# A change to a kernel

A Trainium2 kernel in raw Bass. Each change is traced through the code before it is run; then its result is given, and at the end why.

## The inputs

The reference program's inputs, by name, type and shape:

~~~text
x: float32 [1250, 768]
src: int32 [41250]
dst: int32 [41250]
L0_gnn_Wsrc: float32 [2, 768, 768]
L0_gnn_bsrc: float32 [2, 768]
L0_gnn_Wdst: float32 [2, 768, 768]
L0_gnn_bdst: float32 [2, 768]
L0_gnn_attn: float32 [2, 8, 96]
L0_gnn_ln_w: float32 [2, 768]
L0_gnn_ln_b: float32 [2, 768]
L0_gnn_on_w: float32 [768]
L0_gnn_on_b: float32 [768]
L0_mix_W_qkv: float32 [768, 2304]
L0_mix_b_qkv: float32 [2304]
L0_mix_W_out: float32 [768, 768]
L0_mix_b_out: float32 [768]
L0_ffn_in_weight: float32 [384, 768]
L0_ffn_in_bias: float32 [384]
L0_ffn_out_weight: float32 [384, 768]
~~~

## The kernel

This version passes the check below. Parts that the changes do not touch are left out, as marked.

~~~python
from contextlib import ExitStack, contextmanager
import concourse.bass as bass
from concourse import mybir
F32, BF16, I32 = mybir.dt.float32, mybir.dt.bfloat16, mybir.dt.int32
ALU, ACT, AX = mybir.AluOpType, mybir.ActivationFunctionType, mybir.AxisListType
P = 128
N, D, E = 1250, 768, 41250
LAYERS, H = 2, 8
HD = D // H
NT = -(-N // P)
FULL = N // P
LAST = N - FULL * P
# ... lines 13 to 15 left out
HW = HD + 1
QUAD = 4
# ... lines 18 to 20 left out
HH = H // HM
G = 4
ME = G * P
TILE_BITS = 7
UNROLL = 4
S = 32
# ... lines 27 to 30 left out
NM = -(-TILES // G)
# ... lines 32 to 34 left out
SPLIT = 3
SP_ROWS = SPLIT * S
THIRD, THIRD_BITS = 171, 9
BANK = 512
FAR = 1e30
# ... lines 40 to 44 left out
PAIRS = D // P
# ... lines 46 to 50 left out
class Link:
    def __init__(self, engine, sem, at=0):
        self.engine, self.sem, self.at = engine, sem, at
    def __call__(self, instruction):
        self.at = self.at + 1
        instruction.then_inc(self.sem, 1)
        self.engine.wait_ge(self.sem, self.at)
def allocator(nc, ctx):
    def sb(name, shape, dtype=F32):
        return ctx.enter_context(nc.sbuf_tensor(name, shape, dtype))
# ... lines 61 to 64 left out
        sems = [ctx.enter_context(nc.semaphore(name)) for name in names]
# ... lines 66 to 72 left out
    sems = [ctx.enter_context(nc.semaphore(name)) for name in names]
# ... lines 74 to 82 left out
    def __init__(self, sb, name, sems, count=NT):
# ... lines 84 to 90 left out
        self.stats_done, self.order, self.applied = sems
# ... lines 92 to 240 left out
        at = j * NM
# ... lines 242 to 251 left out
        ident=sb("ident", [P, P]),
        iota_p=sb("iota_p", [P, 1]),
        node_of=sb("node_of", [P, 1]),
        split_of=sb("split_of", [P, 1]),
        iota_row=sb("iota_row", [P, P]),
        nodes=sb("nodes", [P, NT, D]),
        head_mask=sb("head_mask", [P, H]),
# ... lines 259 to 263 left out
        block_of=sb("block_of", [1, NM * G], I32),
# ... lines 265 to 272 left out
        local_rows=dram("local_rows", [NM, G, P], BF16),
# ... lines 274 to 276 left out
        table=dram("table", [NT * P, TX]),
# ... lines 278 to 282 left out
SCANS = 4
# ... lines 284 to 286 left out
JOINED, ALONE = ((0, 1), (2, 3)), (4, 5)
LOOPS = (NM - TAIL) // UNROLL
# ... lines 289 to 291 left out
def places_of(nc, engine, places, m, macros, count=NS):
    return nc.values_load_multi_w_load_instructions(places[0:1, bass.ds(m * G, macros * G)], engines=(engine,), min_val=0, max_val=count - 1,
                                                    skip_runtime_bounds_check_because="a count of the blocks before the last one, or a spare one")[1]
def macro(i, k):
    return i * UNROLL + k, k % UNROLL, i + k // UNROLL
AT_SIGNALS = ("cleared", "index_ready", "index_seen", "place_ready", "turned_done", "bent", "heads_done", "scanned", "raised", "dropped",
              "turned_back", "weights_ready", "lined_ready", "spread_ready", "totalled", "added", "firsts", "merge_ready", "merged",
              "merge_seen", "joined")
def attend_signals(nc):
    return [nc.alloc_semaphore("at_" + s) for s in (*AT_SIGNALS, *(f"{s}{b}" for s in ("local_loaded", "flags_loaded", "gathered") for b in range(UNROLL)))]
class Ahead:
    def __init__(self, nc, sb):
# ... lines 304 to 309 stand in the diff
        self.pair_sign, self.sign_mask = sb("ah_pair_sign", [P, KC]), sb("ah_sign_mask", [P, KC, H])
def attend(layer, ahead, sums, table, local_rows, run_flags, src_index, dst_local, first_dst, still_first, block_of, sum_of,
           iota_row, split_of, ident, head_rows, quarter_mask, dst_rows, sems, nc, **_):
    with ExitStack() as ctx:
        def sb(name, shape, dtype=F32):
            return ctx.enter_context(nc.sbuf_tensor(f"{name}_{layer}", shape, dtype))
        def psum(name):
# ... lines 317 to 323 stand in the diff
        right, shifted = sb("at_right", [P, P]), sb("at_shifted", [P, P])
        rise, drop, first_max = sb("at_rise", [P, 1]), sb("at_drop", [P, G * HH]), sb("at_first_max", [P, 1])
# ... lines 326 to 328 left out
        spread = sb("at_spread", [P, G, H, S])
# ... lines 330 to 336 stand in the diff
        total = [psum(f"at_total{b}") for b in range(2)]
        (cleared, index_ready, index_seen, place_ready, turned_done, bent, heads_done, scanned, raised, dropped, turned_back, weights_ready,
         lined_ready, spread_ready, totalled, added, firsts, merge_ready, merged, merge_seen, joined) = sems[0:len(AT_SIGNALS)]
        local_loaded, flags_loaded, gathered = (
# ... lines 341 to 347 left out
        with nc.Block() as block:
            @block.sync
            def _(sp):
                def load_local(m, b):
                    sp.dma_start(place[b][:], local_rows[bass.ds(m, 1)].rearrange("o j e -> o (j e)").broadcast_to([SP_ROWS, ME])).then_inc(local_loaded[b], 16)
                def load_flags(m, b):
                    sp.dma_start(flags[b][:].rearrange("p k e -> p (k e)"),
                                 run_flags[bass.ds(m, 1)].rearrange("o j f -> (o j) f").unsqueeze(1).broadcast_to([G, S, 2 * P])).then_inc(flags_loaded[b], 16)
                def reload(m, b):
                    sp.wait_ge(turned_done, m * KC + KC)
                    load_local(m + UNROLL, b)
# ... lines 359 to 367 stand in the diff
                for m in range((LOOPS - 1) * UNROLL, NM - UNROLL):
                    reload(m, m % UNROLL)
# ... lines 370 to 413 left out
                def slot(turn, head, first=False, fresh=False):
                    if turn:
                        bend(turn[0], turn[1], 0, first)
                        bend(turn[0], turn[1], 1, first)
                    if head:
                        drops(head[0], head[1])
                        weights(head[0])
                    if turn:
                        bend(turn[0], turn[1], 2, first)
                        bend(turn[0], turn[1], 3, first)
                        bend(turn[0], turn[1], 4, first)
                    if head:
                        factors(head[0], head[1])
                    if turn:
                        bend(turn[0], turn[1], 5, first)
# ... lines 429 to 484 left out
                def slot(turn, head, message):
                    if turn:
                        at = places_of(nc, mybir.EngineType.PE, block_of, turn[0], 1)
                    if message:
                        for pair in range(2):
                            messages(message[0], message[1], pair)
                    if head:
                        sum_heads(head[0], head[1])
                    if turn:
                        for c in range(3):
                            turn_chunk(*turn, at, c)
                    if head:
                        turn_back(head[0])
                    if turn:
                        for c in range(3, 5):
                            turn_chunk(*turn, at, c)
                    if head:
                        sum_drops(head[0])
                    if turn:
                        turn_chunk(*turn, at, 5)
# ... lines 505 to 517 left out
            def _(dve):
                def build_place(m, b, round):
                    dve.wait_ge(local_loaded[b], 16 * (round + 1))
                    dve.tensor_scalar(place[b][:], place[b][:], split_of[0:SP_ROWS], None, ALU.is_equal).then_inc(place_ready, 1)
# ... lines 522 to 560 left out
                def slot(head, message, after=None, fresh=False, more=False):
                    if message:
                        at = places_of(nc, mybir.EngineType.DVE, sum_of, message[0], 1, NS + G - 1)
                    if head:
                        line_up(head[0], fresh)
                        join(head[0])
                    if message:
                        for j in range(G):
                            add_total(message[0], message[1], j, at)
                    if more:
                        copy_index(message[0] + UNROLL, message[1])
                    if head:
                        scan_left(*head)
                        scan_right(head[0], head[1])
                        shift(head[0])
                        first_maximum(head[0])
                    if after:
                        build_place(*after)
                    if head:
                        spread_out(head[0], head[1])
                dve.memset(heads[:, 0:P], 0.0).then_inc(cleared, 1)
                dve.memset(left[1][:], -FAR).then_inc(cleared, 1)
                dve.memset(first_max[:], -FAR).then_inc(cleared, 1)
# ... lines 584 to 591 stand in the diff
                    for b in range(UNROLL):
# ... lines 593 to 604 stand in the diff
                    if j == 1:
# ... lines 606 to 609 left out
                    step(dve.tensor_tensor(known[there], reached[there], cont[there], ALU.add))
# ... lines 611 to 629 stand in the diff
CUTS = [(at, min(CUT, NT * P - at)) for at in range(0, NT * P, CUT)]
assert CUT <= BANK
def load_and_mix(keep, x, src, dst, W_qkv, b_qkv, nodes_t, kv, wq, q_bias, wq_loaded, q_bias_loaded, nc, nodes, ident, iota_p, node_of, iota_row,
                 row_valid, head_mask, head_rows, quarter_mask, src_pad, dst_pad, unsorted, **_):
    with ExitStack() as ctx:
        sb = allocator(nc, ctx)
# ... lines 636 to 642 left out
        here, after, falls = sb("mx_here", [EP, ER]), sb("mx_after", [EP, ER]), sb("mx_falls", [EP, ER])
        count, ones = sb("mx_count", [EP, 1]), sb("mx_ones", [EP, P])
        shift = sb("mx_shift", [P, NT])
        turned = ctx.enter_context(nc.psum_tensor("mx_turned", [P, 2 * BANK], F32))
# ... lines 647 to 807 left out
                def tile(t):
                    b = t % 2
                    dve.wait_ge(key_done, t + 1)
                    step(dve.tensor_tensor(key[:].rearrange("p (s d) -> p s d", s=2), key_ps[:, :, 0:HALF],
                                           kv_bias[:, 0:D].rearrange("p (s d) -> p s d", s=2), ALU.add))
                    dve.sem_inc(key_taken, 1)
                    step(dve.tensor_scalar(key_low[:], key[:], 0.0, None, ALU.min))
                    dve.sem_inc(low_ready, 1)
                    dve.wait_ge(value_done, t + 1)
                    for half in range(2):
                        at = D + half * HALF
                        step(dve.tensor_tensor(value[b][:, half * 3:half * 3 + 3, 0:P],
                                               value_ps[:, half, 0:HALF].rearrange("p (a d) -> p a d", a=3),
                                               kv_bias[:, at:at + HALF].rearrange("p (a d) -> p a d", a=3), ALU.add))
                    dve.sem_inc(value_taken, 1)
                    dve.wait_ge(exp_done, t + 1)
                    step(dve.scalar_tensor_tensor(key_phi[b][:], key[:], 0.0, key_low[:], ALU.max, ALU.add))
                    if t == FULL:
                        step(dve.tensor_scalar(key_phi[b][:], key_phi[b][:], row_valid[:, t:t + 1], None, ALU.mult))
                    dve.sem_inc(kv_in, 1)
                    if t:
                        add_kv(t - 1)
# ... lines 830 to 850 left out
ROWS = 4
def mix_queries_out_and_index(keep, ahead, Wsrc, W_qkv, nodes_t, kv, wq, q_bias, wq_loaded, q_bias_loaded, out_loads, x, dst, w_out, out_bias, offset, out_loaded, mixed_t, x_mix, nc, ident, iota_p, node_of, split_of, iota_row, src_index,
                      dst_local, first_dst, still_first, block_of, sum_of, src_pad, dst_pad, local_rows, global_rows, run_flags, block_list, **_):
    with ExitStack() as ctx:
        sb = allocator(nc, ctx)
        room = sb("mx_room", [P, 6 * BANK])
# ... lines 857 to 863 stand in the diff
        start = sb("ix_start", [P, NS + 1])
        first = sb("ix_first", [P, NS + 1])
        split_i = sb("ix_split_i", [P, 1], I32)
        size, size_i, none = sb("ix_size", [P, NS]), sb("ix_size_i", [P, NS], I32), sb("ix_none", [P, NS])
# ... lines 868 to 878 left out
        row, same, near, diff = (sb("ix_" + s, [1, NM, G]) for s in ("row", "same", "near", "diff"))
        spare = sb("ix_spare", [1, G])
        runs = sb("ix_runs", [P, COLS, 2, P], BF16)
# ... lines 882 to 889 stand in the diff
        x_loaded, kept = (keep([f"mx3_{s}{b}" for b in range(ROWS)]) for s in ("x_loaded", "kept"))
        (order, before_made, dst_loaded, counted, summed, base_made, lists_made, stored, listed,
# ... lines 892 to 894 left out
        gathered = nc.alloc_semaphore("ix_gathered")
        with nc.Block() as block:
            @block.sync
            def _(sp):
                sp.dma_start(dst_i[:], dst.rearrange("(p e) -> p e", p=EP)).then_inc(dst_loaded, 16)
                for f in range(2, PAIRS):
                    sp.wait_ge(q_done, (f - 1) * CH)
                    sp.dma_start(wq[f % 2][:], W_qkv[:, f * P:(f + 1) * P].rearrange("(c p) n -> p c n", p=P)).then_inc(wq_loaded[f % 2], 16)
# ... lines 903 to 909 stand in the diff
                sp.wait_ge(before_made, 1)
# ... lines 911 to 928 left out
            def _(pool):
                pool.memset(before[:], -2.0).then_inc(before_made, 1)
                pool.wait_ge(base_made, 1)
                for c in range(COLS):
                    for k, pad in enumerate((src_pad, dst_pad)):
                        pool.indirect_dma_start(rows_i[:, c, k, :], None, pad.rearrange("(e o) -> e o", o=1),
# ... lines 935 to 944 stand in the diff
                    act.dma_start(x_mix[:, t * D:(t + 1) * D], total[b]).then_inc(kept[b], 16)
# ... lines 946 to 949 left out
                for b in range(ROWS):
# ... lines 951 to 961 stand in the diff
                    last.then_inc(done, 1)
                def query_products(k):
                    f, (at, size) = k // CH, CUTS[k % CH]
                    if k % CH == 0:
                        pe.wait_ge(wq_loaded[f % 2], 16 * (f // 2 + 1))
                    if k > 1:
                        pe.wait_ge(q_taken, k - 1)
                    for c in range(KC):
                        last = pe.matmul(q_ps[k % 2][:, 0:size], wq[f % 2][:, c, :], nodes_t[:, c, at:at + size], start=c == 0, stop=c == KC - 1)
                    last.then_inc(q_done, 1)
                def weigh(k):
                    f, size = k // CH, CUTS[k % CH][1]
                    pe.wait_ge(q_ready, k + 1)
                    if k > 1:
                        pe.wait_ge(out_taken, k - 1)
                    pe.matmul(num_ps[k % 2][:, 0:size], pair_kv[:, f, :], query[k % 2][:, 0:size], start=True, stop=True)
                    pe.matmul(den_ps[k % 2][:, 0:size], pair_sum[:, f, :], query[k % 2][:, 0:size], start=True, stop=True).then_inc(weighed, 1)
                query_products(0)
                pe.wait_ge(pair_ready, 4)
                for k in range(STEPS - 1):
# ... lines 982 to 995 stand in the diff
                    for k, what in enumerate((rows[:, c, 0, :], local[:, c, :])):
                        pe.transpose(ps[:, 1 + k, c * P:(c + 1) * P], what, ident[:]).then_inc(summed, 1)
# ... lines 998 to 1002 left out
                for j in range(G):
                    pe.matmul(ps[j * S:(j + 1) * S, 1, 0:NM], ones[0:1, 0:S], near[:, :, j], start=True, stop=True).then_inc(summed, 1)
                tile(9)
            @block.vector
            def _(dve):
# ... lines 1008 to 1016 stand in the diff
                    f, (at, size) = k // CH, CUTS[k % CH]
                    dve.wait_ge(weighed, k + 1)
# ... lines 1019 to 1022 left out
                def add_tile(t):
                    dve.wait_ge(x_loaded[t % ROWS], 16 * (t // ROWS + 1))
                    row = total[t % ROWS]
# ... lines 1026 to 1132 left out
                dve.wait_ge(zeroed, 2)
                for a in range(0, P, MIX_D):
                    own = slice(a, a + MIX_D)
# ... lines 1136 to 1141 stand in the diff
                    dve.wait_ge(q_exp, k + 1)
                    q_step(dve.tensor_tensor(query[k % 2][:, 0:CUTS[k % CH][1]], high[k % 2][:, 0:CUTS[k % CH][1]], low[k % 2][:, 0:CUTS[k % CH][1]], ALU.add))
                    dve.sem_inc(q_ready, 1)
# ... lines 1145 to 1177 left out
        sb = allocator(nc, ctx)
        nodes_t = turned_nodes(sums)
        kv = sb("mx_kv", [P, PAIRS, P + 1])
        wq, q_bias = [sb(f"mx_wq{b}", [P, KC, P]) for b in range(2)], sb("mx_q_bias", [P, PAIRS])
# ... lines 1182 to 1185 left out
        w_out, out_bias, offset = sb("mx_wo", [P, KC, D]), sb("mx_bo", [P, D]), sb("mx_offset", [P, D])
# ... lines 1187 to 1194 left out
        self.parts, self.kinds, self.width = parts, kinds, max(n for _, n in parts)
        self.total, self.centre = (sb(f"{name}_{s}", [P, kinds * NT]) for s in ("total", "centre"))
        shape = [P, len(parts) + kinds - 1, kinds * self.width]
        self.spread, self.rstd = sb(name + "_spread", shape), sb(name + "_rstd", shape)
# ... lines 1199 to 1216 left out
        low, high = here[0] * self.width, here[-1] * self.width + self.parts[turn - here[-1]][1]
        var, work, spread, rstd = self.var[:, low:high], self.work[:, low:high], self.spread[:, turn, low:high], self.rstd[:, turn, low:high]
# ... lines 1219 to 1226 left out
    def __init__(self, nc, sb, psum, name, layer, sums, nodes, ident, ln_w, ln_b, norms, spare_ps=None, spared=0):
        self.spare_ps, self.spared = spare_ps, spared
        self.norms, self.parts = norms, norms.parts
        self.layer, self.sums, self.nodes, self.ident, self.ln_w, self.ln_b = layer, sums, nodes, ident, ln_w, ln_b
        self.gain, self.offset = sb(name + "_gain", [P, D]), sb(name + "_offset", [P, D])
# ... lines 1232 to 1278 left out
    def add(self, dve, t):
        dve.wait_ge(self.exp_done, t + 1)
        dve.wait_ge(self.lifted, t + 1)
        dve.scalar_tensor_tensor(self.nodes[:, t, :], self.bent[t % 2][:], -1.0, self.nodes[:, t, :], ALU.add, ALU.add,
                                 accum_out=self.norms.total_of(t)).then_inc(self.settled, 1)
        dve.wait_ge(self.settled, t + 1)
        dve.tensor_scalar(self.norms.centre_of(t), self.norms.total_of(t), -1.0 / D, None, ALU.mult).then_inc(self.centred, 1)
# ... lines 1286 to 1297 left out
TURNS = len(TURN_PARTS)
# ... lines 1299 to 1305 stand in the diff
        name = f"pr{layer}"
        room = sums[:].rearrange("p s d -> p (s d)")[:, 0:KC * D]
        w_src, bias = ahead.w_src, [sb(f"{name}_b{s}", [P, D]) for s in range(2)]
        if layer:
            w_dst = room.rearrange("p (c n) -> p c n", c=KC)
            node_t = [sb(f"{name}_node_t{b}", [P, KC, P])[:] for b in range(2)]
# ... lines 1312 to 1316 left out
        parts = [sb(f"{name}_parts{b}", [P, SPLIT, D], BF16) for b in range(2)]
        turned = ctx.enter_context(nc.psum_tensor(name + "_turned", [P, 2 * BANK], F32))
        ps = [ctx.enter_context(nc.psum_tensor(f"{name}_ps{b}", [P, 2, BANK], F32)) for b in range(2)]
# ... lines 1320 to 1325 left out
        settle = Settle(nc, sb, moved_ps, f"se{layer}", layer - 1, sums, nodes, ident, ln_w, ln_b, RowNorms(sb, name + "_norms", TURN_PARTS, 1), ps[1], 3) if layer else None
        dst_row = settle.junk if layer else sb(name + "_dst_row", [P, D])
        attn_rows_loaded, attn_turned, ends_loaded, fresh, rest_cleared, sums_cleared = (nc.alloc_semaphore(f"{name}_{s}") for s in (
            "attn_rows_loaded", "attn_turned", "ends_loaded", "fresh", "rest_cleared", "sums_cleared"))
        MOVES = QS * 16
        held = KC * D if layer else NT * D
        flat = sums[:].rearrange("p s d -> p (s d)")
        def buffer(i):
            return node_t[i % len(node_t)]
        with nc.Block() as block:
            @block.gpsimd
            def _(pool):
# ... lines 1338 to 1343 left out
                for j in range(G):
                    quarter, first, last = slice(j * S, (j + 1) * S), 1 + j * NM * P, (j + 1) * NM * P
                    pool.dma_start(ahead.cont_b[quarter], run_flags[0:1, j, 0:1].broadcast_to([S, 1])).then_inc(ends_loaded, 16)
                    for k, at in enumerate((first, last)):
                        pool.dma_start(ahead.ends[quarter, k:k + 1], global_rows[at:at + 1].rearrange("(o e) -> o e", o=1).broadcast_to([S, 1])).then_inc(ends_loaded, 16)
                if settle:
                    pool.wait_ge(settle.moved, NT)
# ... lines 1351 to 1365 stand in the diff
                    sp.dma_start(into, w[layer].rearrange("(c p) n -> p c n", p=P)).then_inc(loaded, 16)
# ... lines 1367 to 1383 left out
                else:
# ... lines 1385 to 1392 stand in the diff
                for b in range(2):
# ... lines 1394 to 1396 left out
            def _(act):
# ... lines 1398 to 1411 stand in the diff
                if settle:
# ... lines 1413 to 1424 left out
                for t in range(NT):
# ... lines 1426 to 1432 stand in the diff
            def _(pe):
# ... lines 1434 to 1442 left out
                def product(i, w, between=None):
# ... lines 1444 to 1449 left out
                    for half in range(2):
                        if half and between:
                            between()
# ... lines 1453 to 1459 stand in the diff
                        for t in coming[1:2]:
                            turn_tile(t)
                        if turn + 1 == TURNS:
                            turn_tile(NT)
                        for t in moving[0:1]:
                            settle.move(pe, t)
# ... lines 1466 to 1488 left out
                    product(NT + t, w_dst)
# ... lines 1490 to 1501 stand in the diff
                    if t > 1:
                        dve.wait_ge(row_stored[t % 2], 16 * (t // 2))
                    add_bias(t, row, bias[0])
                    step(dve.tensor_tensor(prod[:], row[:, 0:D], attn_lin[:], ALU.mult))
# ... lines 1506 to 1518 stand in the diff
                    step(dve.tensor_scalar(size[:], turned_attn, -1.0, None, ALU.mult))
# ... lines 1520 to 1562 left out
                dve.wait_ge(fresh, 1)
                for b in range(UNROLL):
# ... lines 1565 to 1571 stand in the diff
    with ExitStack() as ctx:
        sb = allocator(nc, ctx)
# ... lines 1574 to 1578 left out
        bias = sb("fi_bias", [P, HC])
        shift = sb("fi_shift", [P, NT])
        junk = [sb(f"fi_junk{b}", [P, D]) for b in range(2)]
        node_t = [sb(f"fi_node_t{b}", [P, KC, P]) for b in range(2)]
        hidden = [sb(f"fi_hidden{b}", [P, HC, P]) for b in range(2)]
        turned = ctx.enter_context(nc.psum_tensor("fi_turned", [P, 2 * BANK], F32))
        hidden_ps = [ctx.enter_context(nc.psum_tensor(f"fi_hidden_ps{b}", [P, BANK], F32)) for b in range(2)]
        out_ps = ctx.enter_context(nc.psum_tensor("fi_out_ps", [P, 2, BANK], F32))
# ... lines 1587 to 1594 left out
        settle = Settle(nc, sb, moved_ps, "se", LAYERS - 1, sums, nodes, ident, ln_w, ln_b, norms, out_ps, NT - 2)
        SETTLED, SUMMED, SCALED = range(3)
# ... lines 1597 to 1599 left out
        with nc.Block() as block:
# ... lines 1601 to 1673 left out
            def _(pe):
# ... lines 1675 to 1690 left out
                def put_out(t):
                    pe.wait_ge(hidden_ready, HC * (t + 1))
                    for half in range(2):
                        if t:
                            pe.wait_ge(added, 2 * t + half - 1)
                        for c in range(HC):
                            last = pe.matmul(out_ps[:, half, 0:HALF], hidden[t % 2][:, c, :], w_out[:, c, half * HALF:(half + 1) * HALF],
                                             start=c == 0, stop=c == HC - 1)
                        last.then_inc(out_done, 1)
# ... lines 1700 to 1708 left out
                for turn in range(-2, TURNS):
# ... lines 1710 to 1714 left out
                            turn_weights()
# ... lines 1716 to 1730 stand in the diff
                put_out(NT - 1)
            @block.vector
            def _(dve):
# ... lines 1734 to 1746 left out
                def add(t):
                    dve.wait_ge(node_ready, t + 1)
                    for half in range(2):
                        row = y[:, t, half * HALF:(half + 1) * HALF]
                        dve.wait_ge(out_done, 2 * t + half + 1)
                        dve.tensor_tensor(row, out_ps[:, half, 0:HALF], row, ALU.add).then_inc(added, 1)
                def scale(turn):
# ... lines 1754 to 1760 left out
                    for t in tiles(turn - SCALED)[0:1]:
                        step(dve.tensor_tensor(shift[:, t:t + 2], norms.centre[:, SCALED * NT + t:SCALED * NT + t + 2],
                                               norms.rstd[:, turn, 2 * SCALED:2 * SCALED + 2], ALU.mult))
                        dve.sem_inc(scaled, 1)
                for turn in range(-2, TURNS):
# ... lines 1766 to 1771 stand in the diff
                        settle.close(dve, t, norms.total_of(t, SUMMED))
# ... lines 1773 to 1780 stand in the diff
                        dve.wait_ge(y_loaded[t // 2], 16)
# ... lines 1782 to 1798 left out
def program(nc, x, src, dst, Wsrc, bsrc, Wdst, bdst, attn, ln_w, ln_b, on_w, on_b, W_qkv, b_qkv, W_out, b_out,
            in_weight, in_bias, out_weight, out):
    with ExitStack() as ctx:
        k = persistent(nc, allocator(nc, ctx))
        sums = allocator(nc, ctx)("sums", [P, NS + G - 1, HH * HW])
        sems = attend_signals(nc)
        with ExitStack() as inner, ExitStack() as held:
            ahead, worn = Ahead(nc, allocator(nc, inner)), []
            mix(lambda names: kept_signals(nc, held, worn, names), ahead, sums, Wsrc, x, src, dst, W_qkv, b_qkv, W_out, b_out, on_b, k)
# ... lines 1808 to 1814 stand in the diff
        finish(on_w, in_weight, in_bias, out_weight, out, ln_w, ln_b, sums, **k)
# ... lines 1816 to 1834 left out
~~~

## The check

Each version is built for the chip and then run in the instruction-level simulator with its race detector on. The run must end, and the outputs must be finite and agree with the reference within bounds. A version can fail by a data race, a semaphore race, a deadlock, NaN or inf, wrong values, a read of memory that it has not written, or a refusal by the build. The simulator fills memory that was never written with NaN and refuses most reads of bytes that still belong to an earlier tile. The race detector takes semaphore waits and drains, with what follows from them, as order. Queue order serves between TensorE's matmuls and transposes, except in the row-tile case below; on another engine it does not order a compute instruction's write after an earlier compute instruction's read, whatever the distance. It also counts as data races, when nothing orders them, two engines on one PSUM bank and 32-partition quadrant, reads included; two matmuls from different row tiles of one tiling mode into one bank and quadrant; and two Pool instructions in which different Q7 cores both read or both write the same 16 partitions, the cores being counted from each operand's start partition. A wait on an engine's compute instruction covers its earlier compute instructions. Most reads of SBUF or PSUM bytes last written under another tensor's name are refused, padding included.

## Change 1, to the kernel above

~~~diff
--- before.py
+++ after.py
@@ -304,6 +304,7 @@
         self.room = sb("ah_room", [P, 2 * G * TX])
         self.w_src, self.w_loaded = self.room[:, 0:KC * D].rearrange("p (c n) -> p c n", c=KC), nc.alloc_semaphore("ah_w_loaded")
         self.rows = [self.room[:, b * G * TX:(b + 1) * G * TX].rearrange("p (j x) -> p j x", j=G) for b in range(2)]
+        self.place = [sb(f"ah_place{b}", [SP_ROWS, ME], BF16) for b in range(2)]
         self.index = [sb(f"ah_index{b}", [P, G], I32) for b in range(UNROLL)]
         self.attn_rows, self.attn_size, self.attn_sign = sb("ah_attn_rows", [KC, P]), sb("ah_attn_size", [P, KC]), sb("ah_attn_sign", [P, KC])
         self.cont_b, self.ends = sb("ah_cont_b", [P, 1], BF16), sb("ah_ends", [P, 2])
@@ -317,7 +318,7 @@
             return ctx.enter_context(nc.psum_tensor(f"{name}_{layer}", [P, BANK], F32))
         rows = [*ahead.rows, *(sb(f"at_rows{b}", [P, G, TX])[:] for b in range(2, UNROLL))]
         index, attn_size, pair_sign, sign_mask = ahead.index, ahead.attn_size, ahead.pair_sign, ahead.sign_mask
-        place = [sb(f"at_place{b}", [SP_ROWS, ME], BF16) for b in range(UNROLL)]
+        place = [*ahead.place, *(sb(f"at_place{b}", [SP_ROWS, ME], BF16) for b in range(2, UNROLL))]
         relu = [sb(f"at_relu{c}", [P, ME]) for c in range(KC)]
         flags = [sb(f"at_flags{b}", [P, 2, P], BF16) for b in range(UNROLL)]
         left = [sb(f"at_left{b}", [P, P]) for b in range(2)]
@@ -330,7 +331,7 @@
         reached, known, apart = sb("at_reached", [P, 1]), sb("at_known", [P, 1]), sb("at_apart", [P, 1])
         cont, single, cont_b, ends = sb("at_cont", [P, 1]), sb("at_single", [P, 1]), ahead.cont_b, ahead.ends
         gap, merge = sb("at_gap", [P, 2, G * HH]), sb("at_merge", [P, G, 2, HH])
-        scaled = [spread[:].rearrange("p j h d -> p (j h d)")[:, k * HW:(k + 1) * HW] for k in range(HH)]
+        scaled = [[spread[:].rearrange("p j h d -> p (j h d)")[:, (j * HH + k) * HW:(j * HH + k + 1) * HW] for k in range(HH)] for j in range(G - 1)]
         turned = [psum(f"at_turned{c}") for c in range(BANKS)]
         heads = psum("at_heads")
         back = psum("at_back")
@@ -359,9 +360,9 @@
                     sp.wait_ge(scanned, m * SCANS + (SCANS + 2))
                     load_flags(m + UNROLL, b)
                 for b in range(UNROLL):
-                    load_local(b, b)
-                for b in range(UNROLL):
                     load_flags(b, b)
+                    if b > 1:
+                        load_local(b, b)
                 with sp.Fori(0, LOOPS - 1) as i:
                     for b in range(UNROLL):
                         reload(i * UNROLL + b, b)
@@ -584,8 +585,11 @@
                 dve.wait_ge(cleared, 3)
                 dve.sem_inc(scanned, SCANS)
                 dve.sem_inc(raised, 1)
-                for m in range(2):
-                    build_place(*macro(0, m))
+                step = Link(dve, firsts)
+                step(dve.memset(known[:], 0.0))
+                step(dve.tensor_copy(cont[:], cont_b[:]))
+                step(dve.tensor_tensor(single[:], ends[:, 0:1], ends[:, 1:2], ALU.not_equal))
+                step(dve.tensor_scalar(single[:], single[:], -FAR, None, ALU.mult))
                 slot(None, None, macro(0, 2))
                 slot(macro(0, 0), None, None, fresh=True)
                 with dve.Fori(0, LOOPS) as i:
@@ -593,12 +597,7 @@
                         slot(macro(i, b + 1), macro(i, b), macro(i, b + 3), more=True)
                 slot(macro(LOOPS, 1), macro(LOOPS, 0))
                 slot(macro(LOOPS, 2), macro(LOOPS, 1))
-                slot(None, macro(LOOPS, 2))
-                step = Link(dve, firsts)
-                step(dve.memset(known[:], 0.0))
-                step(dve.tensor_copy(cont[:], cont_b[:]))
-                step(dve.tensor_tensor(single[:], ends[:, 0:1], ends[:, 1:2], ALU.not_equal))
-                step(dve.tensor_scalar(single[:], single[:], -FAR, None, ALU.mult))
+                dve.wait_ge(scanned, NM * SCANS + SCANS)
                 carry = left[(NM - 1) % 2]
                 for j in range(1, G):
                     here, there = slice((j - 1) * S, j * S), slice(j * S, (j + 1) * S)
@@ -611,19 +610,22 @@
                 step(dve.tensor_tensor(apart[:], known[:], first_max[:], ALU.subtract))
                 step(dve.tensor_scalar(gap[:].rearrange("p s k -> p (s k)"), quarter_mask[:].rearrange("p s k -> p (s k)"), apart[:], 0.0, ALU.mult, ALU.max))
                 dve.sem_inc(merge_ready, 1)
+                slot(None, macro(LOOPS, 2))
+                at = places_of(nc, mybir.EngineType.DVE, block_of, 0, 1)
                 dve.wait_ge(merge_seen, G - 1)
                 dve.wait_ge(added, NM * ADDS + ADDS)
-                at = places_of(nc, mybir.EngineType.DVE, block_of, 0, 1)
                 for j in range(1, G):
                     spare = sums[:, NS + j - 1, :].rearrange("p (k d) -> p k d", k=HH)
+                    for k in range(HH):
+                        dve.tensor_scalar(scaled[j - 1][k], spare[:, k], merge[:, j, 0, k:k + 1], None, ALU.mult).then_inc(firsts, 1)
+                step.at += HH * (G - 1)
+                for j in range(1, G):
                     into = sums[:, bass.ds(at[j], 1), :].rearrange("p o (k d) -> p (o k) d", k=HH)
+                    dve.wait_ge(firsts, step.at)
                     for k in range(HH):
-                        dve.tensor_scalar(scaled[k], spare[:, k], merge[:, j, 0, k:k + 1], None, ALU.mult).then_inc(firsts, 1)
-                    dve.wait_ge(firsts, step.at + HH)
-                    for k in range(HH):
-                        dve.scalar_tensor_tensor(into[:, k], into[:, k], merge[:, j, 1, k:k + 1], scaled[k], ALU.mult, ALU.add).then_inc(firsts, 1)
-                    step.at += 2 * HH
-                    dve.wait_ge(firsts, step.at)
+                        dve.scalar_tensor_tensor(into[:, k], into[:, k], merge[:, j, 1, k:k + 1], scaled[j - 1][k], ALU.mult, ALU.add).then_inc(firsts, 1)
+                    step.at += HH
+                dve.wait_ge(firsts, step.at)
 PARTS = ((0, 3), (3, 3), (6, 4))
 W_KV = 2 * D
 CUT = -(-NT * P // 3)
@@ -857,7 +859,7 @@
         total = [room[:, b * D:(b + 1) * D] for b in range(ROWS)]
         low, high, query = ([room[:, (2 * k + b) * BANK:(2 * k + b + 1) * BANK] for b in range(2)] for k in range(3))
         pair_kv, pair_sum = sb("mx_pair_kv", [P, PAIRS, P]), sb("mx_pair_sum", [P, PAIRS, P])
-        den = sb("mx_den", [P, BANK])
+        den, minus_bias = sb("mx_den", [P, BANK]), sb("mx_minus_bias", [P, PAIRS])
         before = sb("ix_before", [1, 1])
         dst_i, dst_f, junk = sb("ix_dst_i", [EP, ER], I32), sb("ix_dst_f", [EP, ER]), sb("ix_junk", [EP, ER])
         count, ones = sb("ix_count", [EP, NS]), sb("ix_ones", [EP, P])
@@ -882,8 +884,8 @@
         banks = ctx.enter_context(nc.psum_tensor("mx_banks", [P, 8, BANK], F32))
         q_ps, num_ps, den_ps = ([banks[:, 2 * k + b, :] for b in range(2)] for k in range(3))
         out_ps, ps = [banks[:, 6:8, :], banks[:, 0:2, :]], banks[:, 2:5, :]
-        zeroed, pair_ready, q_done, q_low, q_exp, q_ready, weighed, q_taken, out_taken, q_order = keep(["mx2_" + s for s in (
-            "zeroed", "pair_ready", "q_done", "q_low", "q_exp", "q_ready", "weighed", "q_taken", "out_taken", "order")])
+        zeroed, pair_ready, q_done, q_low, q_exp, q_ready, weighed, q_taken, out_taken, q_order, bias_turned = keep(["mx2_" + s for s in (
+            "zeroed", "pair_ready", "q_done", "q_low", "q_exp", "q_ready", "weighed", "q_taken", "out_taken", "order", "bias_turned")])
         CH = len(CUTS)
         STEPS = PAIRS * CH
         done, summed_up = keep(["mx3_" + s for s in ("done", "summed_up")])
@@ -903,7 +905,7 @@
                     if f == 2:
                         for to, what, loaded in out_loads:
                             sp.dma_start(to, what).then_inc(loaded, 16)
-                sp.wait_ge(out_taken, STEPS)
+                sp.wait_ge(weighed, STEPS)
                 for t in range(ROWS):
                     sp.dma_start(total[t], x[t * P:(t + 1) * P, :]).then_inc(x_loaded[t], 16)
                 sp.dma_start(ahead.w_src, Wsrc[0].rearrange("(c p) n -> p c n", p=P)).then_inc(ahead.w_loaded, 16)
@@ -935,10 +937,15 @@
                                                 bass.IndirectOffsetOnAxis(base_i[:, c:c + 1], 0)).then_inc(gathered, 16)
             @block.scalar
             def _(act):
+                act.wait_ge(bias_turned, 1)
                 for k in range(STEPS):
-                    size = CUTS[k % CH][1]
+                    f, size = k // CH, CUTS[k % CH][1]
+                    act.wait_ge(q_done, k + 1)
+                    if k > 1:
+                        act.wait_ge(q_ready, k - 1)
+                    act.activation(low[k % 2][:, 0:size], q_ps[k % 2][:, 0:size], ACT.Relu, bias=minus_bias[:, f:f + 1], scale=-1.0).then_inc(q_low, 1)
                     act.wait_ge(q_low, k + 1)
-                    act.activation(low[k % 2][:, 0:size], low[k % 2][:, 0:size], ACT.Exp).then_inc(q_exp, 1)
+                    act.activation(low[k % 2][:, 0:size], low[k % 2][:, 0:size], ACT.Exp, scale=-1.0).then_inc(q_exp, 1)
                 for t in range(NT):
                     b, to = t % ROWS, t + ROWS
                     act.wait_ge(summed_up, t + 1)
@@ -951,11 +958,13 @@
                     act.wait_ge(kept[b], 16 * len(range(b, NT, ROWS)))
             @block.tensor
             def _(pe):
-                def tile(t):
+                def tile(t, between=None):
                     pe.wait_ge(out_taken, STEPS - CH + ((t + 1) * P - 1) // CUT + 1)
                     if t > 1:
                         pe.wait_ge(summed_up, t - 1)
                     for half in range(2):
+                        if half and between:
+                            between()
                         for c in range(KC):
                             last = pe.matmul(out_ps[t % 2][:, half, 0:HALF], mixed_t[:, c, t * P:(t + 1) * P], w_out[:, c, half * HALF:(half + 1) * HALF],
                                              start=c == 0, stop=c == KC - 1)
@@ -982,14 +991,13 @@
                     query_products(k + 1)
                     weigh(k)
                 pe.wait_ge(out_loaded, 48)
-                tile(0)
-                weigh(STEPS - 1)
+                tile(0, lambda: weigh(STEPS - 1))
                 pe.wait_ge(q_taken, STEPS)
-                for t in range(1, 4):
+                for t in range(1, 5):
                     tile(t)
                 pe.wait_ge(counted, 1)
                 pe.matmul(ps[:, 0, 0:NS], ones[:], count[:], start=True, stop=True).then_inc(summed, 1)
-                for t in range(4, 7):
+                for t in range(5, 7):
                     tile(t)
                 pe.wait_ge(cols_ready, 2)
                 for c in range(COLS):
@@ -1008,9 +1016,7 @@
                 step, q_step = Link(dve, order), Link(dve, q_order)
                 def clip(k):
                     f, size = k // CH, CUTS[k % CH][1]
-                    dve.wait_ge(q_done, k + 1)
-                    q_step(dve.tensor_scalar(low[k % 2][:, 0:size], q_ps[k % 2][:, 0:size], q_bias[:, f:f + 1], 0.0, ALU.add, ALU.min))
-                    dve.sem_inc(q_low, 1)
+                    dve.wait_ge(q_low, k + 1)
                     q_step(dve.tensor_scalar(high[k % 2][:, 0:size], q_ps[k % 2][:, 0:size], q_bias[:, f:f + 1], 0.0, ALU.add, ALU.max))
                     dve.sem_inc(q_taken, 1)
                 def divide(k):
@@ -1136,6 +1142,7 @@
                     dve.tensor_copy(pair_kv[own, :, a:a + MIX_D], kv[own, :, a:a + MIX_D]).then_inc(pair_ready, 1)
                     dve.tensor_copy(pair_sum[own, :, a:a + MIX_D], kv[own, :, P:P + 1].broadcast_to([MIX_D, PAIRS, MIX_D])).then_inc(pair_ready, 1)
                 dve.wait_ge(q_bias_loaded, 16)
+                dve.tensor_scalar(minus_bias[:], q_bias[:], -1.0, None, ALU.mult).then_inc(bias_turned, 1)
                 clip(0)
                 prepare()
                 for k in range(STEPS):
@@ -1299,7 +1306,9 @@
 assert sum(n for _, n in TURN_PARTS) == NT
 def turned_in(turn):
     return range(TURN_PARTS[turn][0], sum(TURN_PARTS[turn])) if 0 <= turn < TURNS else ()
-def turnover(layer, ahead, Wsrc, bsrc, Wdst, bdst, attn, ln_w, ln_b, sums, dst_rows, worn, index_ready, gathered, nc, ident, nodes, table, head_mask,
+def heads_half(ap, half):
+    return ap.rearrange("p (g x) -> p g x", x=H * QUAD)[:, :, half * H * QUAD // 2:(half + 1) * H * QUAD // 2]
+def turnover(layer, ahead, Wsrc, bsrc, Wdst, bdst, attn, ln_w, ln_b, sums, dst_rows, worn, index_ready, place_ready, local_loaded, gathered, nc, ident, split_of, local_rows, nodes, table, head_mask,
              src_index, run_flags, global_rows, **_):
     with ExitStack() as ctx:
         sb = allocator(nc, ctx)
@@ -1351,15 +1360,20 @@
                 pool.memset(flat[:, held:], 0.0).then_inc(rest_cleared, 1)
                 for b in range(2):
                     pool.wait_ge(row_stored[b], 16 * NT // 2)
-                pool.wait_ge(product_done, NT)
+                pool.wait_ge(product_done, 2 * NT)
                 pool.wait_ge(index_ready, UNROLL)
                 for b in range(2):
                     for j in range(G):
                         pool.sem_inc(rest_cleared, 1)
                         pool.indirect_dma_start(ahead.rows[b][:, j, :], None, table,
                                                 bass.IndirectOffsetOnAxis(ahead.index[b][:, j:j + 1], 0)).then_inc(gathered[b], 16)
-                pool.wait_ge(product_done, 2 * NT)
-                pool.memset(flat[:, 0:held], 0.0).then_inc(sums_cleared, 1)
+                if settle:
+                    pool.wait_ge(product_done, 4 * NT)
+                    pool.memset(flat[:, 0:held], 0.0).then_inc(sums_cleared, 1)
+                else:
+                    for t in range(NT):
+                        pool.wait_ge(product_done, 2 * (NT + t + 1))
+                        pool.memset(node_t[t], 0.0).then_inc(sums_cleared, 1)
             @block.sync
             def _(sp):
                 def load_w(into, w, loaded):
@@ -1385,8 +1399,11 @@
                     load_w(w_dst, Wdst, dst_w_loaded)
                     for t in range(NT):
                         store(t)
+                sp.wait_ge(fresh, 1)
+                for b in range(2):
+                    sp.dma_start(ahead.place[b][:], local_rows[b:b + 1].rearrange("o j e -> o (j e)").broadcast_to([SP_ROWS, ME])).then_inc(local_loaded[b], 16)
                 for t in range(NT):
-                    sp.wait_ge(split_done, SPLIT * t + SPLIT)
+                    sp.wait_ge(split_done, 2 * (SPLIT * t + SPLIT))
                     for q in range(QS if t + 1 < NT else QS // 2):
                         sp.dma_start(dst_rows[:, t + q * NT, :], parts[t % 2][q * S:(q + 1) * S, :, :]).then_inc(parts_moved[t % 2], 16)
                 sp.wait_ge(ends_loaded, 16 * 3 * G)
@@ -1398,14 +1415,15 @@
                 def copy_turned(i):
                     act.wait_ge(turned_done, i + 1)
                     if i >= len(node_t):
-                        act.wait_ge(product_done, i - len(node_t) + 1)
+                        act.wait_ge(product_done, 2 * (i - len(node_t) + 1))
                     act.activation(buffer(i), turned[:, 0:D].rearrange("p (c n) -> p c n", c=KC), ACT.Copy).then_inc(node_t_ready, 1)
                 def split(t):
                     if t > 1:
                         act.wait_ge(parts_moved[t % 2], MOVES * (t // 2))
                     for s in range(SPLIT):
-                        act.wait_ge(split_ready, SPLIT * t + s + 1)
-                        act.activation(parts[t % 2][:, s, :], dst_row[:], ACT.Copy).then_inc(split_done, 1)
+                        for half in range(2):
+                            act.wait_ge(split_ready, 2 * (SPLIT * t + s) + half + 1)
+                            act.activation(heads_half(parts[t % 2][:, s, :], half), heads_half(dst_row[:], half), ACT.Copy).then_inc(split_done, 1)
                 def scale_attn():
                     act.wait_ge(attn_loaded, 16)
                     act.activation(by_head(attn_lin[:]), prod[:].rearrange("p (h g r) -> p h g r", h=H, r=QUAD), ACT.Copy, scale=SLOPE).then_inc(attn_ready, 1)
@@ -1426,7 +1444,7 @@
                     if settle and t + 1 < NT:
                         copy_turned(NT + t + 1)
                     split(t)
-                act.wait_ge(split_done, SPLIT * NT)
+                act.wait_ge(split_done, 2 * SPLIT * NT)
                 for q in range(QS // 2, QS):
                     act.dma_start(dst_rows[:, NT - 1 + q * NT, :], parts[(NT - 1) % 2][q * S:(q + 1) * S, :, :]).then_inc(parts_moved[(NT - 1) % 2], 16)
             @block.tensor
@@ -1453,7 +1471,7 @@
                         for c in range(KC):
                             last = pe.matmul(ps[i % 2][:, half, 0:HALF], buffer(i)[:, c, :], w[:, c, half * HALF:(half + 1) * HALF],
                                              start=c == 0, stop=c == KC - 1)
-                    last.then_inc(product_done, 1)
+                        last.then_inc(product_done, 1)
                 def first_pass(turn):
                     coming, moving = turned_in(turn), turned_in(turn + 2)
                     def between():
@@ -1490,12 +1508,14 @@
             @block.vector
             def _(dve):
                 step, settling = Link(dve, order), Link(dve, settle.order) if settle else None
-                def add_bias(i, row, offset):
-                    dve.wait_ge(product_done, i + 1)
+                def add_bias(i, row, offset, ready=()):
                     for half in range(2):
                         heads = slice(half * H // 2, (half + 1) * H // 2)
+                        dve.wait_ge(product_done, 2 * i + half + 1)
                         step(dve.tensor_tensor(by_head(row[:, 0:D])[:, heads], ps[i % 2][:, half, 0:HALF].rearrange("p (h g r) -> p h g r", h=H // 2, r=QUAD),
                                                offset[:, half * HALF:(half + 1) * HALF].rearrange("p (h g r) -> p h g r", h=H // 2, r=QUAD), ALU.add))
+                        for signal in ready:
+                            dve.sem_inc(signal, 1)
                     dve.sem_inc(product_taken, 1)
                 def source(t):
                     row = src_row[t % 2]
@@ -1506,13 +1526,14 @@
                     step(dve.tensor_reduce(row[:, D + 1::QUAD], by_head(prod[:]), AX.XY, ALU.add))
                     dve.sem_inc(row_ready, 1)
                 def destination(t):
-                    add_bias(NT + t, dst_row, bias[1])
-                    dve.sem_inc(split_ready, 1)
+                    add_bias(NT + t, dst_row, bias[1], (split_ready,))
                     for s in range(SPLIT - 1):
-                        dve.wait_ge(split_done, SPLIT * t + s + 1)
-                        step(dve.tensor_tensor(dst_row[:], dst_row[:], parts[t % 2][:, s, :], ALU.subtract))
-                        dve.sem_inc(split_ready, 1)
-                    dve.wait_ge(split_done, SPLIT * t + SPLIT)
+                        for half in range(2):
+                            dve.wait_ge(split_done, 2 * (SPLIT * t + s) + half + 1)
+                            rest = heads_half(dst_row[:], half)
+                            step(dve.tensor_tensor(rest, rest, heads_half(parts[t % 2][:, s, :], half), ALU.subtract))
+                            dve.sem_inc(split_ready, 1)
+                    dve.wait_ge(split_done, 2 * (SPLIT * t + SPLIT))
                 def turn_attn():
                     size, sign, turned_attn = ahead.attn_size, ahead.attn_sign, moved_ps[:, 0, 0:KC]
                     dve.wait_ge(attn_turned, 1)
@@ -1565,7 +1586,11 @@
                     dve.tensor_copy(ahead.index[b][:], rows_of(src_index, b)).then_inc(index_ready, 1)
                 destination(1)
                 turn_attn()
-                for t in range(2, NT):
+                destination(2)
+                for b in range(2):
+                    dve.wait_ge(local_loaded[b], 16)
+                    dve.tensor_scalar(ahead.place[b][:], ahead.place[b][:], split_of[0:SP_ROWS], None, ALU.is_equal).then_inc(place_ready, 1)
+                for t in range(3, NT):
                     destination(t)
 LAST_PARTS = tuple((t, 2) for t in range(0, NT, 2))
 def finish(on_w, in_weight, in_bias, out_weight, out, ln_w, ln_b, sums, nc, ident, nodes, x_mix, **_):
@@ -1716,15 +1741,15 @@
                     else:
                         one, two = tiles(turn - SCALED)
                         turn_node(one)
+                        if turn == SCALED:
+                            pe.wait_ge(w_out_loaded, 32)
+                        else:
+                            put_out(one - 1)
                         turn_node(two)
                         hide(one)
                         for t in moving[0:1]:
                             settle.move(pe, t)
-                        if turn == SCALED:
-                            pe.wait_ge(w_out_loaded, 32)
                         hide(two)
-                        if one:
-                            put_out(one - 1)
                         for t in moving[1:2]:
                             settle.move(pe, t)
                         put_out(one)
@@ -1766,6 +1791,8 @@
                     closing, summing, done = tiles(turn), tiles(turn - SUMMED), tiles(turn - SCALED - 1)
                     if turn == 0:
                         dve.wait_ge(settle.loaded, 32)
+                    for t in done[0:1]:
+                        add(t)
                     for t in closing[0:1]:
                         settle.shrink(dve, t)
                         settle.shrink(dve, t + 1)
@@ -1773,8 +1800,6 @@
                         settle.close(dve, t + 1, norms.total_of(t + 1, SUMMED))
                         centre_h(t)
                         centre_h(t + 1)
-                    for t in done[0:1]:
-                        add(t)
                     if turn == SUMMED:
                         dve.wait_ge(gain_loaded, 16)
                     for t in summing[0:1]:
@@ -1808,7 +1833,8 @@
             dst_rows = inner.enter_context(nc.sbuf_tensor("dst_rows", [SP_ROWS, NS, D], BF16, side="right"))
             for layer in range(LAYERS):
                 turnover(layer, ahead, Wsrc, bsrc, Wdst, bdst, attn, ln_w, ln_b, sums, dst_rows, worn=sems[0:-UNROLL] if layer else worn,
-                         index_ready=sems[AT_SIGNALS.index("index_ready")], gathered=sems[-UNROLL:], **k)
+                         index_ready=sems[AT_SIGNALS.index("index_ready")], place_ready=sems[AT_SIGNALS.index("place_ready")],
+                         local_loaded=sems[len(AT_SIGNALS):len(AT_SIGNALS) + 2], gathered=sems[-UNROLL:], **k)
                 if layer == 0:
                     held.close()
                 attend(layer, ahead, sums, dst_rows=dst_rows, sems=sems, **k)
~~~

### Trace

**Step 1. Hunks in order.**
- `Ahead`: two new bf16 `[96, 512]` buffers `ah_place`; `attend` allocates only places 2 and 3.
- `scaled` becomes three sets of `HH` slices over `spread`.
- SP in `attend`: local loads only for b of 2 and 3, after each flags load.
- DVE in `attend`: known/cont/single move to the front; merge preparation moves before the last message; the scaling runs first for every j.
- Mix: ACT computes `low`; new `minus_bias`, `bias_turned`; SP waits `weighed`; `weigh(17)` sits inside tile 0; tile 4 is earlier.
- Turnover: `product_done` and `split_done` count halves; Pool clears per tile in layer 0; the first two places are loaded and built here.
- Finish: `put_out(one - 1)`, the `w_out_loaded` wait and the first `add` come earlier.
- `program`: passes the two signals.

**Step 2. Place counts.** Turnover gives `local_loaded[0]` and `[1]` 16 each, and DVE adds 2 to `place_ready`. The slice `sems[21:23]` is right: 21 names in AT_SIGNALS, then local_loaded0 to 3. In `attend`, `reload(0, 0)` brings `local_loaded[0]` to 32, and round 1 waits 16·2 = 32. Build 2 is `macro(0, 2)`, and the loop's `macro(i, b + 3)` goes on from 3, so the order is unchanged. SP waits `fresh` before the DMA, as DVE does before incrementing `index_ready`. Whether the clears precede `fresh` is in left-out lines, but `index_ready` already rests on the same signal. The bytes are written by that DMA under the name `ah_place`, then by the DVE after `wait_ge(local_loaded[b], 16)`, in place, and the PE reads them through the same list.

**Step 3. Could turnover stall on the place load?** DVE reaches it after `destination(2)`. SP issues both loads before its first `split_done` wait, so the later parts moves do not hold them up. `destination(2)` needs ACT to split tile 2, which needs `parts_moved[0]` at MOVES from SP's tile 0 move, which needs only DVE's earlier work. No cycle.

**Step 4. Split counts.** Tile t makes two `split_ready` increments in `add_bias` and two for each of two subtractions: 6. ACT waits 6t + 2s + half + 1, from 1 to 6 for t = 0 and 55 to 60 for t = 9. DVE waits for 6t + 2s + half + 1 on `split_done` before rewriting that half, and for 6t + 6 at the end. The halves must match: `heads_half` takes 16 of every 32 columns, 4 heads of 4. `by_head(...)[:, heads]` takes heads 0 to 3, and the column stride `D + 1::QUAD` and `r=QUAD` fit a (g h r) layout; the definition of `by_head` is left out. SP waits 6(t + 1), ACT at the end 60. Agreed.

**Step 5. Product counts.** Each product increments after each half: product i ends at 2i + 2. DVE waits 2i + half + 1, reading bank `half` of `ps[i % 2]` while the PE fills the other bank, so no bank is shared. ACT's buffer reuse waits 2(i − len + 1). Pool's gather into the room that `w_src` uses waits 20 = all source products. The layer 1 clear waits 40. In layer 0, `node_t[t]` is cleared after 2(10 + t + 1), when product 10 + t has ended; its earlier reader, product t, precedes. `sums_cleared` then counts to ten in layer 0. Whether it is waited on is left out; the printed lines show no wait that the new count contradicts.

**Step 6. Mix arithmetic and order.** Relu(−q − b) is −min(q + b, 0); Exp with scale −1 then gives exp(min(q + b, 0)), as before. ACT at k waits `q_done` k + 1; DVE's `clip` waits `q_low` k + 1 before reading the same bank, so the two reads do not collide, which the Trainium skill on PSUM says they would even as reads. PE refills after `q_taken`. `low[k % 2]` is rewritten after `q_ready` k − 1, when query k − 2 is finished. For k = 2 that is 1, query 0; DVE computes query 0 after `q_exp` 1, which ACT supplies before step 2. For k = 17 it needs 16. No cycle. ACT starts after `bias_turned`, and DVE issues that before `clip(0)`. The names in `keep` and the targets number 11 each.

**Step 7. SP's wait on `weighed`.** x goes into `room`, over low, high and query. `weighed` 18 means every query matmul has ended; each query was written from low and high before. `divide` uses `den`, a buffer of its own, and PSUM as far as printed; its middle lines are left out. The x load under the last divide is therefore ordered against all printed room accesses.

**Step 8. Tile 0 and tile 4.** CUT = 427, STEPS = 18. Tile 0 waits `out_taken` 16 and writes banks 6 and 7. `weigh(17)` between writes banks 3 and 5 after `out_taken` 16, when divides 0 to 15 are over. Tile 1 uses banks 0 and 1 after `q_taken` 18. The counting matmul writes bank 2, `num_ps[0]`, last read by divide 16; tile 3 waits 15 + 511 // 427 + 1 = 17. Bank 3 needs 18, which tile 6 (895 // 427 = 2) waits for. Tile 4 needs `summed_up` 3 before the counting matmul. Would DVE wait on `summed` before adding tile 2? That tail is left out; it cannot be settled.

**Step 9. `attend` merge, front.** `step` clears known and writes cont and single from `cont_b` and `ends`, loaded in turnover where SP waits 16·12. `scanned` starts with SCANS, each macro adds 4, so `NM * SCANS + SCANS` is reached when the last macro, `macro(LOOPS, 2)`, is scanned. The flags reload at SCANS + 2 fits two flag scans, then shift and first maximum. `first_max` and `left` are thus finished before being read.

**Step 10. `merge_ready` before the last message.** ACT and PE may now merge while DVE still adds the last totals. Formerly the linked steps made those adds complete first. If the PE's merge wrote a `total` bank, this would collide; its tail (lines 505 to 517) is left out. ACT's `merge_seen` is met independently of DVE's last slot, so no cycle appears.

**Step 11. Scaling.** `scaled` overwrites `spread` after `added` reaches `NM * ADDS + ADDS`, so the PE's last messages have been totalled. Size: if HM·32 = 128 rows, HH = 2, and 3·2·97 = 582 floats fit in 4·8·32 = 1024; the line giving HM is left out. Six increments, then a wait on all; each j adds 2 and the next j waits for them, so two equal `at[j]` are ordered. The spare rows are read only in the first loop and `into` writes indices below NS.

**Step 12. Finish.** At turn T, one = d + 2, with d the DVE's first done tile. `put_out(d + 1)` needs `added` for d; DVE now does `add(d)` first in the turn, and its `out_done` came from `put_out(d)` ending turn T − 1. `put_out(one)` needs `add(d + 1)`, whose place is left out, fed by the earlier `put_out(d + 1)`. At turn SCALED the `w_out_loaded` wait precedes moving tile 8 to PSUM; whether the load waits on that move is left out.

**Step 13. Space.** Mix and turnover grow by 2 KiB plus 24 bytes; `attend` is neutral. The total cannot be formed.

**Step 14. Weighing.** Every printed count closes. Left open, among others, are the hidden tails in steps 8, 10 and 12: two possible stalls and a possible bank conflict. The riskiest new access is DVE's write of `scaled` over `spread`, closed by `dve.wait_ge(added, NM * ADDS + ADDS)`. The forecast is a pass, with a stall as the likeliest alternative.

Verdict before the run: it passes the check (chance of passing: 66 in 100).

### Result

The version passed the check. It also gave the right result on a Trainium2 chip.

## Why change 1 passed

A near version failed with a data race:

~~~text
PsumBankConflict: PSUM bank conflict (core 0): Activation READ(mx_banks) and the earlier DVE READ(mx_banks) both use PSUM bank 0, partitions 0-31, and nothing orders them: the earlier instruction is DVE instruction #166 and engine Activation is only synchronized with DVE instructions through #165.
[cut]
~~~

From that version to this one:

~~~diff
--- before.py
+++ after.py
@@ -976,5 +976,4 @@
                     if k > 1:
                         pe.wait_ge(q_taken, k - 1)
-                        pe.wait_ge(q_low, k - 1)
                     for c in range(KC):
                         last = pe.matmul(q_ps[k % 2][:, 0:size], wq[f % 2][:, c, :], nodes_t[:, c, at:at + size], start=c == 0, stop=c == KC - 1)
@@ -995,5 +994,4 @@
                 tile(0, lambda: weigh(STEPS - 1))
                 pe.wait_ge(q_taken, STEPS)
-                pe.wait_ge(q_low, STEPS)
                 for t in range(1, 5):
                     tile(t)
@@ -1019,5 +1017,5 @@
                 def clip(k):
                     f, size = k // CH, CUTS[k % CH][1]
-                    dve.wait_ge(q_done, k + 1)
+                    dve.wait_ge(q_low, k + 1)
                     q_step(dve.tensor_scalar(high[k % 2][:, 0:size], q_ps[k % 2][:, 0:size], q_bias[:, f:f + 1], 0.0, ALU.add, ALU.max))
                     dve.sem_inc(q_taken, 1)
~~~

The place that the near version broke is the query PSUM bank, which now has two readers. ACT reads `q_ps[k % 2]` for `low`, and DVE reads the same bank for `high`; the Trainium skill on PSUM says that two engines on one bank and quadrant collide, reads against reads included.

In the near version each engine waited for `q_done` at `k + 1` and neither for the other's read of step k, so nothing ordered those two reads. Its message names exactly this: an Activation READ and an earlier DVE READ of `mx_banks`, bank 0, partitions 0-31, with Activation synchronized only through DVE #165, not #166. Its extra PE waits on `q_low` only held back PE's later writes, the refills and tile 1; they put no order between the two readers.

Here `clip` has `dve.wait_ge(q_low, k + 1)`, and `q_low` is incremented by the Relu that reads the bank, so DVE reads after ACT has finished. The other direction holds too: ACT's next read of that bank needs `q_done` for step k + 2, which PE produces only after `q_taken` reaches k + 1. Because `q_taken` now implies `q_low`, the two PE waits could go: `pe.wait_ge(q_taken, STEPS)` also covers the last Relu before tile 1 writes banks 0 and 1.

The trace in hindsight. The forecast was right. Step 6 decided it: it quotes the `q_low` wait and says that the reads would otherwise collide.

Step 3 is too narrow where it says that SP's tile 0 move "needs only DVE's earlier work": the move also needs ACT's six copies for `split_done`, and it now stands behind `sp.wait_ge(fresh, 1)`, whose signal is raised in left-out lines; the pass bears out its conclusion. A second slip is in step 13: "Mix and turnover grow by 2 KiB plus 24 bytes". The two `ah_place` buffers add 2 · 512 · 2 = 2048 bytes to both, but the 24 bytes of `mx_minus_bias` belong to mix alone.

Step 14 names the `scaled` write as riskiest; the near run shows the shared bank was the closer risk, already closed in step 6.

Steps 2, 4, 5, 7, 8, 10, 11 and 12 say that they lean on left-out lines; step 9 leans on the unprinted bodies of the scans without saying so. The pass settles, for this check, the possible stalls of steps 8 and 12 and the bank doubt of step 10.

To carry over. When a second engine is given a read of a PSUM bank that another engine also reads, check that one reader waits on the other's completion; a shared wait on the producing matmul, or a wait by the refilling engine, does not order the two reads.
